# A change to a kernel

A Trainium2 kernel in Tile for eight cores. Each change is traced through the code before it is run; then its result is given, and at the end why.

## The inputs

From the reference program:

~~~python
kernel_name = 'mk_adj_resnorm_d4_adj_r2_2b5698'
~~~

The reference program's inputs, by name, type and shape, before any split over the cores:

~~~text
x: bfloat16 [2048, 64]
adj: bfloat16 [2048, 2048]
L0_gnn_theta: bfloat16 [2]
L0_gnn_W: bfloat16 [64, 64]
L0_gnn_b: bfloat16 [64]
L1_gnn_t: bfloat16 [1]
L2_gnn_W: bfloat16 [128, 64]
L2_gnn_b: bfloat16 [64]
L3_gnn_weight: bfloat16 [64, 64]
~~~

## The kernel

This version passes the check below.

~~~python
from concourse import mybir
import concourse.bass as bass
F32 = mybir.dt.float32
BF = mybir.dt.bfloat16
F16 = mybir.dt.float16
U32 = mybir.dt.uint32
AF = mybir.ActivationFunctionType
ALU = mybir.AluOpType
ET = mybir.EngineType
X = mybir.AxisListType.X
EPS = 1e-5
HALVES = ((0, 64), (64, 128))
def input_shard_spec():
    return {}
def group_slots(eng, pid):
    g = pid // 2
    h1, h0 = g // 2, g % 2
    return [eng.snap(e) for e in (g, h1 * 2 + (1 - h0), (1 - h1) * 2 + h0, (1 - h1) * 2 + (1 - h0))]
def kernel(tc, ins, outs):
    nc = tc.nc
    with tc.sbuf_pool(name="sb", bufs=1) as sb, tc.psum_pool(name="pm", bufs=1) as pm, tc.psum_pool(
        name="px", bufs=2
    ) as px, tc.manual_schedule(engines={ET.PE, ET.DVE, ET.Activation, ET.Pool, ET.SP}):
        _body(tc, nc, ins, outs, sb, pm, px)
def _body(tc, nc, ins, outs, sb, pm, px):
    adj, x, out = ins["adj"], ins["x"], outs[0]
    V, S, G, T = nc.vector, nc.scalar, nc.gpsimd, nc.tensor
    cdr = nc.dram_tensor("cdr", [2, 2048], F32)
    tbl = nc.dram_tensor("tbl", [2048, 256], F16)
    def tl(shape, dt, name):
        return sb.tile(shape, dt, name=name)
    pv = nc.vector.partition_id()
    vg = group_slots(nc.vector, pv)
    vr = [nc.vector.snap(e * 2) for e in vg]
    vown = [nc.vector.snap(pv % 2 * 2 + t) for t in range(2)]
    vsib = [nc.vector.snap(2 - pv % 2 * 2 + t) for t in range(2)]
    wr = tl([64, 3, 64], BF, "wr")
    w0 = tl([64, 64], BF, "w0")
    xo = tl([128, 2, 64], BF, "xo")
    th = tl([128, 2], BF, "th")
    S.dma_start(out=th[:], in_=ins["L0_gnn_theta"][:].unsqueeze(0).broadcast_to([128, 2]))
    S.dma_start(out=wr[:, 2, :], in_=ins["L3_gnn_weight"][:, :])
    ones = tl([128, 128], F32, "ones")
    G.memset(ones[:], 1.0)
    idf = tl([128, 128], F32, "idf")
    G.affine_select(out=idf[:], in_=ones[:], compare_op=ALU.is_equal, fill=0.0, base=0, pattern=[[-1, 128]], channel_multiplier=1)
    G.dma_start(out=wr[:, 0:2, :], in_=ins["L2_gnn_W"][:, :].rearrange("(h k) f -> k h f", k=64))
    G.dma_start(out=w0[:], in_=ins["L0_gnn_W"][:, :])
    gz = tl([128, 8], U32, "gz")
    for i in range(8):
        G.memset(gz[:, i : i + 1], 256 * i)
    e1 = tl([128, 1], F32, "e1")
    G.memset(e1[:], EPS)
    E = tl([128, 2, 128, 4], F16, "E")
    G.memset(E[:], 0.0)
    bb0 = tl([128, 64], BF, "bb0")
    bb2 = tl([128, 64], BF, "bb2")
    zb = tl([128, 512], BF, "zb")
    V.memset(zb[:], 0.0)
    idb = tl([128, 128], BF, "idb")
    V.tensor_copy(idb[:], idf[:])
    idh = tl([128, 128], F16, "idh")
    V.tensor_copy(idh[:], idf[:])
    xg = tl([128, 4], U32, "xg")
    for i in range(4):
        V.tensor_copy(xg[:, i : i + 1], gz[:, bass.ds(vr[i], 1)])
    cen = tl([64, 64], F16, "cen")
    V.tensor_scalar(cen[:], idf[0:64, 0:64], -1.0 / 64, None, op0=ALU.add)
    wcat = tl([64, 256], F16, "wcat")
    V.tensor_copy(wcat[:, 0:64], idf[0:64, 0:64])
    ps = nc.sync.partition_id()
    sg = group_slots(nc.sync, ps)
    sown = nc.sync.snap(ps % 2 * 2)
    ssib = nc.sync.snap(2 - ps % 2 * 2)
    adv = adj[:, :].rearrange("(a q) c -> a q c", q=4)
    Ao = [tl([128, 2, 512], BF, f"Ao{c}") for c in range(4)]
    As = [tl([128, 2, 512], BF, f"As{c}") for c in range(4)]
    Ag = [tl([128, 12, 512], BF, f"Ag{c}") for c in range(4)]
    def load(dst, g, q, n, c):
        nc.sync.dma_start(out=dst, in_=adv[bass.ds(sg[g] * 128, 128), q if n == 4 else bass.ds(q, n), bass.ds(sg[c] * 512, 512)])
    def load_rows(c, g, q, n):
        k = 4 * (g - 1) + q
        load(Ag[c][:, k : k + n, :], g, slice(0, 4) if n == 4 else q, n, c)
    def gate(dst):
        G.memset(dst, 0.0)
    for c in range(4):
        load(Ao[c][:], 0, sown, 2, c)
    nc.sync.dma_start(out=xo[:], in_=x[:, :].rearrange("(a q) f -> a q f", q=4)[bass.ds(sg[0] * 128, 128), bass.ds(sown, 2), :])
    load(As[0][:], 0, ssib, 2, 0)
    for q in range(3):
        load_rows(0, 1, q, 1)
    dall = tl([128, 8, 2], F32, "dall")
    vall = tl([128, 8, 2], F32, "vall")
    call = tl([128, 8, 2], F32, "call")
    Yall = [tl([128, 8, 64], F16, f"Yall{t}") for t in range(2)]
    Y3all = [tl([128, 8, 64], F16, f"Y3all{t}") for t in range(2)]
    oall = tl([128, 8, 2, 64], BF, "oall")
    shared = [dall[:], vall[:], call[:], tbl[:, :], Yall[0][:], Yall[1][:], Y3all[0][:], Y3all[1][:], oall[:]]
    with tc.collective(replica_groups=[list(range(8))], shared_outs=shared, sems=10) as cc:
        def bcast(i, dst, src, pat):
            cc.remote_dma_broadcast_einops(dst[:], src[:], remote_sem=cc.sems[i], repeat=pat)
            cc.wait_inc(cc.sems[i], 16, acquire=[dst[:]])
        tg = tl([128, 2], F32, "tg")
        S.activation(tg[:], th[:], AF.Sigmoid)
        t0i = tl([128, 1, 128], F32, "t0i")
        S.activation(t0i[:, 0, :], idf[:], AF.Copy, scale=tg[:, 0:1])
        warm = tl([128, 1], F32, "warm")
        S.activation(warm[:], e1[:], AF.Abs_reciprocal_sqrt)
        def fill(n, nm):
            pf = pm.tile([128, 512], F32, name=nm)
            for _ in range(n):
                T.matmul(pf[:], lhsT=zb[:, 0:128], rhs=zb[:], start=True, stop=True, skip_group_check=True)
        AT = [tl([128, 4, 256], BF, f"AT{g}") for g in range(4)]
        rs = tl([128, 2, 4], F32, "rs")
        junks = [tl([128, 512], BF, f"junk{i}") for i in range(4)]
        wc = tl([64, 256], F16, "wc")
        w0c = tl([64, 256], F16, "w0c")
        w3t = tl([64, 64], F16, "w3t")
        xT = tl([64, 2, 128], BF, "xT")
        tm = tl([128, 2, 256], F16, "tm")
        fill(4, "pm00")
        pz = pm.tile([64, 64], BF, name="pm10")
        T.transpose(pz[:], wr[:, 2, :], idb[0:64, 0:64])
        fill(1, "pm00")
        V.tensor_copy(wcat[:, 64:128], wr[:, 1, :])
        V.tensor_copy(wcat[:, 128:192], wr[:, 0, :])
        V.tensor_copy(w3t[:], pz[:])
        p1 = pm.tile([64, 64], F32, name="pm01")
        T.matmul(p1[:], lhsT=w3t[:], rhs=cen[:], start=True, stop=True)
        dmine = tl([128, 2], F32, "dmine")
        for g in range(4):
            pool, nm = (px, "px") if g < 2 else (pm, f"pm2{g % 2}")
            pt = pool.tile([128, 4, 2, 128], BF, name=nm)
            for q in range(4):
                for it in range(2):
                    T.transpose(pt[:, q, it, :], Ao[g][:, it, q::4], idb[:])
            for t in range(2):
                V.tensor_scalar(junks[2 * (g % 2) + t][:], Ao[g][:, t, :], 1.0, None, op0=ALU.mult, op1=ALU.add, accum_out=rs[:, t, g : g + 1])
            if g == 0:
                V.tensor_copy(wcat[:, 192:256], p1[:])
            if g == 3:
                V.tensor_reduce(dmine[:], rs[:], axis=X, op=ALU.add)
                bcast(0, dall, dmine, "R p f -> S p R f")
                gate(Ag[0][:, 3, 0:1])
                load_rows(0, 1, 3, 1)
                for gg in (2, 3):
                    for q2 in range(4):
                        load_rows(0, gg, q2, 1)
                load(As[1][:], 0, ssib, 2, 1)
                load_rows(1, 1, 0, 2)
            S.copy(AT[g][:], pt[:].rearrange("p a b c -> p a (b c)"))
            if g == 1:
                p1 = pm.tile([64, 256], F32, name="pm11")
                T.matmul(p1[:], lhsT=cen[:], rhs=wcat[:], start=True, stop=True)
                S.copy(wc[:], p1[:])
        Bo = tl([128, 2, 256], F16, "Bo")
        B = tl([128, 14, 256], F16, "B")
        rdo = tl([128, 2], F32, "rdo")
        V.reciprocal(rdo[:], dmine[:])
        rto = tl([128, 2], F32, "rto")
        for t in range(2):
            u = 1 - t
            V.tensor_scalar(Bo[:, t : t + 1, 128 * u : 128 * u + 128], AT[0][:, bass.ds(vown[t], 1), 128 * u : 128 * u + 128], rdo[:, t : t + 1], tg[:, 1:2], op0=ALU.mult, op1=ALU.mult)
        p3 = px.tile([64, 2, 128], BF, name="px")
        for t in range(2):
            T.transpose(p3[:, t, :], xo[:, t, :], idb[:])
        fill(3, "pm00")
        P = [[None, None] for _ in range(4)]
        for c in range(3):
            for t in range(2):
                P[c][t] = pm.tile([128, 512], F32, name=f"pm{c}{t}")
        def rows(c, kt, c0=0, c1=512):
            return As[c][:, kt, c0:c1] if kt < 2 else Ag[c][:, kt - 2, c0:c1]
        def own(c, ts=((0, 1), (1, 0), (0, 0), (1, 1))):
            for kt, t in ts:
                T.matmul(P[c][t][:], lhsT=Bo[:, kt, 128 * t : 128 * t + 128], rhs=Ao[c][:, kt, :], start=kt != t, stop=False, skip_group_check=True)
        def chunk(c, ts, k0, k1=14):
            for kt in range(k0, k1):
                for t in ts:
                    T.matmul(P[c][t][:], lhsT=B[:, kt, 128 * t : 128 * t + 128], rhs=rows(c, kt), start=False, stop=kt == 13, skip_group_check=True)
        for c in range(3):
            own(c, ((0, 1), (1, 0)))
        p2 = px.tile([64, 256], F32, name="px")
        T.matmul(p2[:], lhsT=w0[:], rhs=wc[:], start=True, stop=True)
        ri = tl([128, 16], F32, "ri")
        drel = tl([128, 16], F32, "drel")
        for i in range(4):
            V.tensor_copy(drel[:, 4 * i : 4 * i + 4], dall[:, bass.ds(vr[i], 2), :].rearrange("p s t -> p (s t)"))
        V.reciprocal(ri[:], drel[:])
        dinv = tl([128, 16], F32, "dinv")
        S.activation(dinv[:], drel[:], AF.Abs_reciprocal_sqrt)
        rdt = tl([128, 16], F32, "rdt")
        V.tensor_scalar(rdt[:], ri[:], tg[:, 1:2], None, op0=ALU.mult)
        def mkb_act(k0, k1):
            for kt in range(k0, k1):
                S.activation(B[:, kt, :], AT[(kt + 2) // 4][:, (kt + 2) % 4, :], AF.Copy, scale=rdt[:, kt + 2 : kt + 3])
        def mkb(k0, k1):
            for kt in range(k0, k1):
                V.tensor_scalar(B[:, kt, :], AT[(kt + 2) // 4][:, (kt + 2) % 4, :], rdt[:, kt + 2 : kt + 3], None, op0=ALU.mult)
        def rel(src, name):
            r = tl([128, 16], F32, name)
            for i in range(4):
                V.tensor_copy(r[:, 4 * i : 4 * i + 4], src[:, bass.ds(vr[i], 2), :].rearrange("p s t -> p (s t)"))
            return r
        def hilo(src, name):
            hl = tl([128, 2, 16], BF, name)
            V.tensor_copy(hl[:, 0, :], src)
            V.tensor_tensor(hl[:, 1, :], src, hl[:, 0, :], op=ALU.subtract)
            return hl
        def matvec(hl, name):
            p = px.tile([128, 2, 2], F32, name="px")
            for kt in range(16):
                for t in range(2):
                    T.matmul(p[:, t, :], lhsT=AT[kt // 4][:, kt % 4, 128 * t : 128 * t + 128], rhs=hl[:, :, kt], start=(kt == 0 and t == 0), stop=(kt == 15), skip_group_check=True)
            r = tl([128, 2], F32, name)
            V.tensor_reduce(r[:], p[:], axis=X, op=ALU.add)
            return r
        V.tensor_scalar(rto[:], rdo[:], tg[:, 1:2], None, op0=ALU.mult)
        dhl = hilo(dinv[:], "dhl")
        for t in range(2):
            V.scalar_tensor_tensor(Bo[:, t : t + 1, 128 * t : 128 * t + 128], AT[0][:, bass.ds(vown[t], 1), 128 * t : 128 * t + 128], rto[:, t : t + 1], t0i[:], op0=ALU.mult, op1=ALU.add)
        rsb = tl([128, 2], F32, "rsb")
        V.tensor_copy(rsb[:], rdt[:, bass.ds(vsib[0], 2)])
        for t in range(2):
            V.tensor_scalar(B[:, t : t + 1, :], AT[0][:, bass.ds(vsib[t], 1), :], rsb[:, t : t + 1], None, op0=ALU.mult)
        q1 = matvec(dhl, "q1")
        mkb(2, 4)
        vm = tl([128, 2], F32, "vm")
        V.tensor_tensor(vm[:], q1[:], rdo[:], op=ALU.mult)
        bcast(1, vall, vm, "R p f -> S p R f")
        gate(Ag[1][:, 2, 0:1])
        G.dma_start(out=bb0[:], in_=ins["L0_gnn_b"][:].unsqueeze(0).broadcast_to([128, 64]))
        G.dma_start(out=bb2[:], in_=ins["L2_gnn_b"][:].unsqueeze(0).broadcast_to([128, 64]))
        for gg, q in ((1, 2), (2, 0), (2, 2)):
            load_rows(1, gg, q, 2)
        for c in range(3):
            own(c, ((0, 0), (1, 1)))
        mkb_act(10, 14)
        S.copy(xT[:], p3[:])
        S.copy(w0c[:], p2[:])
        mkb(4, 10)
        dg = tl([128, 2, 128], F16, "dg")
        for t in range(2):
            V.tensor_copy(E[:, t, :, bass.ds(vown[t], 1)], idb[:].unsqueeze(2))
        for t in range(2):
            S.activation(dg[:, t, :], idf[:], AF.Copy, scale=dmine[:, t : t + 1])
        chunk(0, (0, 1), 0, 3)
        dio = tl([128, 2], F32, "dio")
        S.activation(dio[:], dmine[:], AF.Abs_reciprocal_sqrt)
        z1 = tl([128, 2], F32, "z1")
        V.tensor_scalar(z1[:], q1[:], tg[:, 0:1], None, op0=ALU.mult)
        vhl = hilo(rel(vall, "vrel")[:], "vhl")
        q2 = matvec(vhl, "q2")
        z2 = tl([128, 2], F32, "z2")
        V.scalar_tensor_tensor(z2[:], q2[:], tg[:, 1:2], z1[:], op0=ALU.mult, op1=ALU.add)
        z3 = tl([128, 2], F32, "z3")
        V.tensor_tensor(z3[:], z2[:], dio[:], op=ALU.mult)
        z4 = tl([128, 2], F32, "z4")
        V.scalar_tensor_tensor(z4[:], z3[:], 1.0, dmine[:], op0=ALU.add, op1=ALU.mult)
        ic = tl([128, 2], F32, "ic")
        cm = tl([128, 2], F32, "cm")
        S.activation(cm[:], z4[:], AF.Abs_reciprocal_sqrt)
        bcast(2, call, cm, "R p f -> S p R f")
        gate(Ag[1][:, 8, 0:1])
        for q in (0, 2):
            load_rows(1, 3, q, 2)
        nc.sync.dma_start(out=cdr[0, :].rearrange("(r p t) -> p r t", p=128, t=2), in_=call[:])
        nc.sync.dma_start(out=cdr[1, :].rearrange("(g p q) -> p g q", p=128, q=4), in_=call[:].rearrange("p (g s) t -> p g (s t)", s=2))
        cb = [tl([128, 512], F32, f"cb{c}") for c in range(4)]
        load(As[2][:], 0, ssib, 2, 2)
        for gg in range(1, 3):
            load_rows(2, gg, 0, 4)
        for c in range(4):
            h = c // 3
            nc.sync.dma_start(out=cb[c][:], in_=cdr[h : h + 1, bass.ds(sg[c] * 512, 512)].broadcast_to([128, 512]))
        load_rows(2, 3, 0, 4)
        load(As[3][:], 0, ssib, 2, 3)
        for gg in range(1, 4):
            load_rows(3, gg, 0, 4)
        V.reciprocal(ic[:], cm[:])
        chunk(0, (0, 1), 3)
        for t in range(2):
            T.matmul(P[0][t][:], lhsT=dg[:, t, :], rhs=E[:, t, :, :].rearrange("p a b -> p (a b)"), start=False, stop=True, skip_group_check=True)
        p4 = px.tile([128, 2, 256], F32, name="px")
        for t in range(2):
            T.matmul(p4[:, t, :], lhsT=xT[:, t, :], rhs=w0c[:], start=True, stop=True)
        S.copy(tm[:], p4[:])
        tall = tbl[:, :].rearrange("(r p t) f -> p r t f", p=128, t=2)
        inc = cc.remote_dma_broadcast_einops(tall, tm[:], remote_sem=cc.sems[3], repeat="R p t f -> S p R t f")
        cc.wait_inc(cc.sems[3], inc, acquire=[tall])
        th3 = tl([128, 4, 256], F16, "th3")
        nc.sync.dma_start(out=th3[:].rearrange("p (s t) f -> p s (t f)", s=2), in_=tbl[:, :].rearrange("(r p t) f -> p r (t f)", p=128, t=2)[:, bass.ds(sg[3] * 2, 2), :])
        ATa = tl([128, 8, 2, 256], BF, "ATa")
        for i in range(4):
            V.tensor_copy(ATa[:, bass.ds(vr[i], 2), :, :], AT[i][:].rearrange("p (s t) i -> p s t i", s=2))
        xb = tl([128, 2, 64], F32, "xb")
        V.tensor_tensor(xb[:], xo[:], bb0[:].unsqueeze(1).broadcast_to([128, 2, 64]), op=ALU.add)
        xi0 = tl([128, 2, 64], F16, "xi0")
        for t in range(2):
            V.tensor_scalar(xi0[:, t, :], xb[:, t, :], ic[:, t : t + 1], None, op0=ALU.mult)
        chunk(1, (0, 1), 0)
        p5 = px.tile([64, 2, 128], F16, name="px")
        for t in range(2):
            T.transpose(p5[:, t, :], xi0[:, t, :], idh[:])
        xiT = tl([64, 2, 128], F16, "xiT")
        S.copy(xiT[:], p5[:])
        eb = tl([128, 2], F32, "eb")
        V.tensor_scalar(eb[:], z4[:], EPS * EPS / 0.81, None, op0=ALU.mult)
        dgr = tl([128, 2], F32, "dgr")
        V.tensor_scalar(dgr[:], dmine[:], 1.0, 1.0, op0=ALU.add, op1=ALU.max)
        fl = tl([128, 2], F32, "fl")
        V.tensor_tensor(fl[:], dgr[:], dgr[:], op=ALU.mult)
        V.tensor_scalar(fl[:], fl[:], 1e-24, None, op0=ALU.mult)
        W = [tl([128, 2048], F32, f"W{t}") for t in range(2)]
        cv = [tl([128, 24], F32, f"cv{t}") for t in range(2)]
        ev = [tl([128, 24], F32, f"ev{t}") for t in range(2)]
        Gt = [tl([128, 4, 256], F16, f"G{t}") for t in range(2)]
        v8 = [tl([128, 8], F32, f"v8{t}") for t in range(2)]
        xi = [tl([128, 8], U32, f"xi{t}") for t in range(2)]
        xr = [tl([128, 8], U32, f"xr{t}") for t in range(2)]
        def scaled(c, t):
            V.tensor_tensor(
                W[t][:, 512 * c : 512 * c + 512].rearrange("p (s k t) -> p s k t", s=2, t=2),
                P[c][t][:].rearrange("p (k s t) -> p s k t", s=2, t=2),
                cb[c][:].rearrange("p (s k t) -> p s k t", s=2, t=2),
                op=ALU.mult,
            )
        def topk(c, t):
            V.max(cv[t][:, 8 * c : 8 * c + 8], W[t][:, 512 * c : 512 * c + 512])
        def early(t):
            V.max(v8[t][:], cv[t][:])
            V.max_index(xr[t][:], v8[t][:], W[t][:, 0:1536])
            V.tensor_tensor(xi[t][:, 0:4], xr[t][:, 0:4], xg[:, 0:1].broadcast_to([128, 4]), op=ALU.bitwise_xor)
            V.tensor_copy(ev[t][:, 0:4], v8[t][:, 0:4])
            for m in range(4):
                G.indirect_dma_start(out=Gt[t][:, m, :], out_offset=None, in_=tbl[:, :], in_offset=bass.IndirectOffsetOnAxis(ap=xi[t][:, m : m + 1], axis=0))
        for c in (0, 1):
            for t in range(2):
                scaled(c, t)
            for t in range(2):
                topk(c, t)
        for t in range(2):
            chunk(2, (t,), 0)
            scaled(2, t)
            topk(2, t)
            early(t)
        PIECES = (((0, 256), (256, 256)), ((0, 384), (384, 128)))
        Q = [[pm.tile([128, n], F32, name=f"pm{h}{t}") for h, (o, n) in enumerate(PIECES[t])] for t in range(2)]
        x2 = tl([128, 2, 64], F32, "x2")
        ztd = tl([128, 2, 64], F32, "ztd")
        x23 = tl([128, 2, 64], F32, "x23")
        Y = [tl([128, 64], F16, f"Y{t}") for t in range(2)]
        sx = tl([128, 2], F32, "sx")
        junkf = [tl([128, 64], F32, f"junkf{i}") for i in range(4)]
        rr = [tl([128, 1], F32, f"rr{t}") for t in range(2)]
        def half(t, h, k0=0, k1=16):
            o, n = PIECES[t][h]
            for kt in range(k0, min(k1, 2)):
                T.matmul(Q[t][h][:], lhsT=Bo[:, kt, 128 * t : 128 * t + 128], rhs=Ao[3][:, kt, o : o + n], start=kt == 0, stop=False, skip_group_check=True)
            for kt in range(max(k0 - 2, 0), k1 - 2):
                T.matmul(Q[t][h][:], lhsT=B[:, kt, 128 * t : 128 * t + 128], rhs=rows(3, kt, o, o + n), start=False, stop=(kt == 13), skip_group_check=True)
        def cand(t, h):
            o, n = PIECES[t][h]
            V.tensor_tensor(W[t][:, 1536 + o : 1536 + o + n], Q[t][h][:], cb[3][:, o : o + n], op=ALU.mult)
            V.max(ev[t][:, 4 + 8 * h : 12 + 8 * h], W[t][:, 1536 + o : 1536 + o + n])
        pu = [None, None]
        def l0pre(t):
            pu[t] = pm.tile([128, 256], F32, name=f"pm2{t}")
            T.matmul(pu[t][:], lhsT=xiT[:, t, :], rhs=wc[:], start=True, stop=False)
        def l0a(t, eng):
            f8 = sb.tile([128, 8], F32, name=f"f8{t}")
            V.max(f8[:], ev[t][:, 0:20])
            thr = f8[:, 3:4]
            we = sb.tile([128, 4], F32, name=f"we{t}")
            if eng is V:
                V.scalar_tensor_tensor(we[:], ev[t][:, 0:4], thr, ev[t][:, 0:4], op0=ALU.is_ge, op1=ALU.mult)
            else:
                G.tensor_scalar(we[:], ev[t][:, 0:4], thr, None, op0=ALU.is_ge)
                G.tensor_tensor(we[:], we[:], ev[t][:, 0:4], op=ALU.mult)
            M = sb.tile([128, 512], F16, name=f"M{t}")
            for h in range(2):
                w = W[t][:, 1536 + 256 * h : 1792 + 256 * h]
                V.scalar_tensor_tensor(M[:, 256 * h : 256 * h + 256], w, thr, w, op0=ALU.is_ge, op1=ALU.mult)
            dw = sb.tile([128, 4, 128], F16, name=f"dw{t}")
            for m in range(4):
                S.activation(dw[:, m, :], idh[:], AF.Copy, scale=we[:, m : m + 1])
            return M, dw
        def l0t(t, M, copy):
            pt = px.tile([128, 4, 128], F16, name="px")
            for k in range(4):
                T.transpose(pt[:, k, :], M[:, k::4], idh[:])
            MT = sb.tile([128, 4, 128], F16, name=f"MT{t}")
            copy(MT[:, 0:2, :], pt[:, 0:2, :])
            copy(MT[:, 2:4, :], pt[:, 2:4, :])
            return MT
        def l0pe(t, MT, dw):
            for m in range(4):
                T.matmul(pu[t][:], lhsT=dw[:, m, :], rhs=Gt[t][:, m, :], start=False, stop=False)
            for k in range(4):
                T.matmul(pu[t][:], lhsT=MT[:, k, :], rhs=th3[:, k, :], start=False, stop=(k == 3))
        def l0b(t):
            u = pu[t]
            ss = sb.tile([128, 1], F32, name=f"ss{t}")
            ja = sb.tile([128, 64], F32, name=f"ja{t}")
            S.activation(ja[:], u[:, 0:64], AF.Square, scale=((0.81 + EPS) / 64 / 0.81) ** 0.5, accum_out=ss[:])
            S.activation(rr[t][:], ss[:], AF.Abs_reciprocal_sqrt, bias=eb[:, t : t + 1])
            V.tensor_scalar(Y[t][:], u[:, 64:128], rr[t][:], None, op0=ALU.mult)
            bcast(4 + t, Yall[t], Y[t], "R p f -> S p R f")
        def l0z(t):
            u = pu[t]
            V.scalar_tensor_tensor(ztd[:, t, :], u[:, 128:192], rr[t][:], bb2[:], op0=ALU.mult, op1=ALU.add)
            V.scalar_tensor_tensor(ztd[:, t, :], ztd[:, t, :], dgr[:, t : t + 1], Y[t][:], op0=ALU.mult, op1=ALU.add)
            V.tensor_copy(zh[:, t, 0, :], ztd[:, t, :])
            V.tensor_tensor(zh[:, t, 1, :], ztd[:, t, :], zh[:, t, 0, :], op=ALU.subtract)
        def l0x(t):
            u = pu[t]
            S.activation(x2[:, t, :], u[:, 0:64], AF.Copy, scale=rr[t][:])
            S.activation(x23[:, t, :], u[:, 192:256], AF.Copy, scale=rr[t][:])
            S.activation(junkf[t][:], x2[:, t, :], AF.Square, scale=0.125, accum_out=sx[:, t : t + 1])
        zh = tl([128, 2, 2, 64], BF, "zh")
        for h in range(2):
            half(0, h)
            cand(0, h)
        M0, dw0 = l0a(0, V)
        half(1, 0, 0, 12)
        MT0 = l0t(0, M0, S.copy)
        half(1, 0, 12)
        l0pre(0)
        cand(1, 0)
        half(1, 1)
        l0pre(1)
        cand(1, 1)
        l0pe(0, MT0, dw0)
        M1, dw1 = l0a(1, G)
        fill(2, "pm00")
        MT1 = l0t(1, M1, V.tensor_copy)
        l0b(0)
        l0pe(1, MT1, dw1)
        l0z(0)
        l0b(1)
        l0z(1)
        l0x(0)
        l0x(1)
        pa = pm.tile([128, 2, 64], F32, name="pm10")
        def agg(p, t, k, rhs, first, last):
            T.matmul(p[:, t, :], lhsT=ATa[:, k // 2, k % 2, 128 * t : 128 * t + 128], rhs=rhs, start=first, stop=last, skip_group_check=True)
        for r in range(8):
            for t in range(2):
                agg(pa, t, 2 * r, Yall[0][:, r, :], r + t == 0, False)
        fill(3, "pm00")
        for t in range(2):
            for r in range(8):
                agg(pa, t, 2 * r + 1, Yall[1][:, r, :], False, False)
        for h in range(2):
            T.matmul(pa[:], lhsT=idb[:], rhs=zh[:, :, h, :], start=False, stop=h == 1, skip_group_check=True)
        q = tl([128, 2, 64], F16, "q")
        qa = tl([128, 2], F32, "qa")
        qb = tl([128, 2], F32, "qb")
        qc = tl([128, 2], F32, "qc")
        sxe = tl([128, 2], F32, "sxe")
        V.tensor_scalar(sxe[:], sx[:], EPS, None, op0=ALU.add)
        for t in range(2):
            V.tensor_scalar(q[:, t, :], pa[:, t, :], 0.0, 0.0, op0=ALU.max, op1=ALU.add, accum_out=qc[:, t : t + 1])
        k1 = tl([128, 2], F32, "k1")
        V.scalar_tensor_tensor(k1[:], qc[:], 1.0 / 4096, qc[:], op0=ALU.mult, op1=ALU.mult)
        for t in range(2):
            V.scalar_tensor_tensor(junkf[t][:], q[:, t, :], 1.0, q[:, t, :], op0=ALU.mult, op1=ALU.mult, accum_out=qa[:, t : t + 1])
        pq = px.tile([64, 2, 128], F16, name="px")
        for t in range(2):
            T.transpose(pq[:, t, :], q[:, t, :], idh[:])
        qT = tl([64, 2, 128], F16, "qT")
        S.copy(qT[:], pq[:])
        pw = px.tile([128, 2, 64], F32, name="px")
        for t in range(2):
            T.matmul(pw[:, t, :], lhsT=qT[:, t, :], rhs=wc[:, 192:256], start=(t == 0), stop=True, skip_group_check=True)
        rn = tl([128, 2], F32, "rn")
        am = tl([128, 2], F32, "am")
        V.tensor_tensor(am[:], qa[:], fl[:], op=ALU.max)
        S.activation(rn[:], am[:], AF.Abs_reciprocal_sqrt)
        k2 = tl([128, 2], F32, "k2")
        V.scalar_tensor_tensor(k2[:], qa[:], 1.0 / 64, k1[:], op0=ALU.mult, op1=ALU.subtract)
        for t in range(2):
            V.scalar_tensor_tensor(junkf[2 + t][:], q[:, t, :], 2.0 / 64, x2[:, t, :], op0=ALU.mult, op1=ALU.mult, accum_out=qb[:, t : t + 1])
        k3 = tl([128, 2], F32, "k3")
        r3 = tl([128, 2], F32, "r3")
        for t in range(2):
            V.scalar_tensor_tensor(k3[:, t : t + 1], k2[:, t : t + 1], rn[:, t : t + 1], qb[:, t : t + 1], op0=ALU.mult, op1=ALU.add)
        for t in range(2):
            S.activation(r3[:, t : t + 1], k3[:, t : t + 1], AF.Abs_reciprocal_sqrt, scale=rn[:, t : t + 1], bias=sxe[:, t : t + 1])
        y3f = tl([128, 2, 64], F32, "y3f")
        for t in range(2):
            V.scalar_tensor_tensor(y3f[:, t, :], pw[:, t, :], rn[:, t : t + 1], x23[:, t, :], op0=ALU.mult, op1=ALU.add)
        Y3 = [tl([128, 64], F16, f"Y3{t}") for t in range(2)]
        for t in range(2):
            V.tensor_scalar(Y3[t][:], y3f[:, t, :], r3[:, t : t + 1], None, op0=ALU.mult)
            bcast(6 + t, Y3all[t], Y3[t], "R p f -> S p R f")
        u3 = tl([128, 2, 64], F32, "u3")
        for t in range(2):
            V.scalar_tensor_tensor(u3[:, t, :], q[:, t, :], rn[:, t : t + 1], x2[:, t, :], op0=ALU.mult, op1=ALU.add)
        mu = tl([128, 2], F32, "mu")
        V.scalar_tensor_tensor(mu[:], qc[:], 1.0 / 64, rn[:], op0=ALU.mult, op1=ALU.mult)
        x3 = tl([128, 2, 64], F16, "x3")
        for t in range(2):
            V.tensor_scalar(x3[:, t, :], u3[:, t, :], mu[:, t : t + 1], r3[:, t : t + 1], op0=ALU.subtract, op1=ALU.mult)
        fill(8, "pm00")
        pb = pm.tile([128, 2, 64], F32, name="pm11")
        T.matmul(pb[:], lhsT=idh[:], rhs=x3[:], start=True, stop=False, skip_group_check=True)
        for u in range(2):
            for t in range(2):
                for r in range(8):
                    agg(pb, t, 2 * r + u, Y3all[u][:, r, :], False, u == 1 and r == 7)
        gs = tl([128, 2], F32, "gs")
        S.activation(junkf[0][:], pb[:, 0, :], AF.Square, scale=0.125, accum_out=gs[:, 0:1])
        S.activation(junkf[1][:], pb[:, 1, :], AF.Square, scale=0.125, accum_out=gs[:, 1:2])
        gr = tl([128, 2], F32, "gr")
        S.activation(gr[:], gs[:], AF.Abs_reciprocal_sqrt, bias=e1[:])
        o = tl([128, 2, 64], BF, "o")
        V.tensor_scalar(o[:, 0, :], pb[:, 0, :], gr[:, 0:1], None, op0=ALU.mult)
        V.tensor_scalar(o[:, 1, :], pb[:, 1, :], gr[:, 1:2], None, op0=ALU.mult)
        for h, (a, b) in enumerate(HALVES):
            bcast(8 + h, oall[a:b], o[a:b], "R p t f -> S p R t f")
    for h, (a, b) in enumerate(HALVES):
        (nc.sync, nc.scalar)[h].dma_start(
            out=out[:, :].rearrange("(g p q) f -> p g (q f)", p=128, q=4)[a:b],
            in_=oall[a:b].rearrange("p (g s) t f -> p g (s t f)", s=2),
        )
~~~

## The check

Each version is built for the chip and then run in the instruction-level simulator with its race detector on. The run must end, and the outputs must be finite and agree with the reference within bounds. A version can fail by a data race, a semaphore race, a deadlock, NaN or inf, wrong values, a read of memory that it has not written, or a refusal by the build. The simulator fills memory that was never written with NaN and refuses most reads of bytes that still belong to an earlier tile. Tile gives a tile its slot at its first write; tiles of one tag take their slots in the order in which the code first writes them, while other ready work may be reordered; a deadlock over slots is found when the kernel is built.

## Change 1, to the kernel above

~~~diff
--- before.py
+++ after.py
@@ -180,8 +180,6 @@
                     T.matmul(P[c][t][:], lhsT=B[:, kt, 128 * t : 128 * t + 128], rhs=rows(c, kt), start=False, stop=kt == 13, skip_group_check=True)
         for c in range(3):
             own(c, ((0, 1), (1, 0)))
-        p2 = px.tile([64, 256], F32, name="px")
-        T.matmul(p2[:], lhsT=w0[:], rhs=wc[:], start=True, stop=True)
         ri = tl([128, 16], F32, "ri")
         drel = tl([128, 16], F32, "drel")
         for i in range(4):
@@ -228,16 +226,25 @@
         vm = tl([128, 2], F32, "vm")
         V.tensor_tensor(vm[:], q1[:], rdo[:], op=ALU.mult)
         bcast(1, vall, vm, "R p f -> S p R f")
+        p2 = px.tile([64, 256], F32, name="px")
+        T.matmul(p2[:], lhsT=w0[:], rhs=wc[:], start=True, stop=True)
+        for c in range(3):
+            own(c, ((0, 0), (1, 1)))
+        p4 = px.tile([128, 2, 256], F32, name="px")
+        for t in range(2):
+            T.matmul(p4[:, t, :], lhsT=xT[:, t, :], rhs=w0c[:], start=True, stop=True)
+        S.copy(xT[:], p3[:])
+        S.copy(w0c[:], p2[:])
+        S.copy(tm[:], p4[:])
+        tall = tbl[:, :].rearrange("(r p t) f -> p r t f", p=128, t=2)
+        inc = cc.remote_dma_broadcast_einops(tall, tm[:], remote_sem=cc.sems[3], repeat="R p t f -> S p R t f")
+        cc.wait_inc(cc.sems[3], inc, acquire=[tall])
         gate(Ag[1][:, 2, 0:1])
         G.dma_start(out=bb0[:], in_=ins["L0_gnn_b"][:].unsqueeze(0).broadcast_to([128, 64]))
         G.dma_start(out=bb2[:], in_=ins["L2_gnn_b"][:].unsqueeze(0).broadcast_to([128, 64]))
         for gg, q in ((1, 2), (2, 0), (2, 2)):
             load_rows(1, gg, q, 2)
-        for c in range(3):
-            own(c, ((0, 0), (1, 1)))
         mkb_act(10, 14)
-        S.copy(xT[:], p3[:])
-        S.copy(w0c[:], p2[:])
         mkb(4, 10)
         dg = tl([128, 2, 128], F16, "dg")
         for t in range(2):
@@ -268,12 +275,14 @@
         nc.sync.dma_start(out=cdr[1, :].rearrange("(g p q) -> p g q", p=128, q=4), in_=call[:].rearrange("p (g s) t -> p g (s t)", s=2))
         cb = [tl([128, 512], F32, f"cb{c}") for c in range(4)]
         load(As[2][:], 0, ssib, 2, 2)
-        for gg in range(1, 3):
-            load_rows(2, gg, 0, 4)
+        load_rows(2, 1, 0, 4)
+        crow = tl([1, 4, 512], F32, "crow")
         for c in range(4):
             h = c // 3
-            nc.sync.dma_start(out=cb[c][:], in_=cdr[h : h + 1, bass.ds(sg[c] * 512, 512)].broadcast_to([128, 512]))
-        load_rows(2, 3, 0, 4)
+            nc.sync.dma_start(out=crow[:, c, :], in_=cdr[h : h + 1, bass.ds(sg[c] * 512, 512)])
+            G.partition_broadcast(cb[c][:], crow[:, c, :])
+        for gg in range(2, 4):
+            load_rows(2, gg, 0, 4)
         load(As[3][:], 0, ssib, 2, 3)
         for gg in range(1, 4):
             load_rows(3, gg, 0, 4)
@@ -281,13 +290,6 @@
         chunk(0, (0, 1), 3)
         for t in range(2):
             T.matmul(P[0][t][:], lhsT=dg[:, t, :], rhs=E[:, t, :, :].rearrange("p a b -> p (a b)"), start=False, stop=True, skip_group_check=True)
-        p4 = px.tile([128, 2, 256], F32, name="px")
-        for t in range(2):
-            T.matmul(p4[:, t, :], lhsT=xT[:, t, :], rhs=w0c[:], start=True, stop=True)
-        S.copy(tm[:], p4[:])
-        tall = tbl[:, :].rearrange("(r p t) f -> p r t f", p=128, t=2)
-        inc = cc.remote_dma_broadcast_einops(tall, tm[:], remote_sem=cc.sems[3], repeat="R p t f -> S p R t f")
-        cc.wait_inc(cc.sems[3], inc, acquire=[tall])
         th3 = tl([128, 4, 256], F16, "th3")
         nc.sync.dma_start(out=th3[:].rearrange("p (s t) f -> p s (t f)", s=2), in_=tbl[:, :].rearrange("(r p t) f -> p r (t f)", p=128, t=2)[:, bass.ds(sg[3] * 2, 2), :])
         ATa = tl([128, 8, 2, 256], BF, "ATa")
@@ -422,9 +424,9 @@
             half(0, h)
             cand(0, h)
         M0, dw0 = l0a(0, V)
-        half(1, 0, 0, 12)
+        half(1, 0, 0, 14)
         MT0 = l0t(0, M0, S.copy)
-        half(1, 0, 12)
+        half(1, 0, 14)
         l0pre(0)
         cand(1, 0)
         half(1, 1)
@@ -441,6 +443,7 @@
         l0z(1)
         l0x(0)
         l0x(1)
+        fill(3, "pm00")
         pa = pm.tile([128, 2, 64], F32, name="pm10")
         def agg(p, t, k, rhs, first, last):
             T.matmul(p[:, t, :], lhsT=ATa[:, k // 2, k % 2, 128 * t : 128 * t + 128], rhs=rhs, start=first, stop=last, skip_group_check=True)
~~~

### Trace

1. The diff, in order.
 - Hunk 1 removes `p2` (tag `px`) and its matmul from behind the first `own` loop.
 - Hunk 2, behind `bcast(1, ...)`, places `p2`, the second `own` loop, `p4` (tag `px`) with its two matmuls, the copies into `xT`, `w0c` and `tm`, and the `tbl` broadcast on `cc.sems[3]`. The old places of `own` and of the two copies go.
 - Hunk 3 alters the queue order of the `Ag[2]` and `cb` loads, adds `crow` [1, 4, 512] F32, and replaces four broadcast DMAs by a row DMA plus `G.partition_broadcast`.
 - Hunk 4 removes the old `p4`, `tm` and `tbl` lines.
 - Hunk 5 moves the split of `half(1, 0, ...)` from 12 to 14.
 - Hunk 6 adds `fill(3, "pm00")` ahead of `pa`.

2. Removal of the early `p2`. Its matmul reads `w0` and `wc`. `w0` is written by a Pool DMA at the start, `wc` by `S.copy(wc[:], p1[:])` in the g == 1 trip. Both writes still precede the new place. The order of first writes under tag `px` changes, however: formerly pt0, pt1, p3, p2, q1's `p`, q2's `p`, p4; now pt0, pt1, p3, q1's `p`, p2, p4, q2's `p`.

3. Slots of tag `px`, `bufs=2`, by hand. pt0 takes slot 0 and pt1 slot 1; each is freed by its `S.copy(AT[g][:], ...)`. p3 takes slot 0. q1's `p` takes slot 1, written by 32 matmuls, and freed by `V.tensor_reduce(r[:], p[:], ...)`. p2 takes slot 1 after that reduce. So when p4 is first written, slot 0 holds p3 and slot 1 holds p2.

4. What frees those two? The only reader of p3 is `S.copy(xT[:], p3[:])`. The only reader of p2 is `S.copy(w0c[:], p2[:])`. Both lines now stand after the p4 matmuls in the code. Standing later is not by itself fatal: the copies run on ScalarE and the matmuls on TensorE, and the engines have separate instruction streams. In the kernel before the change, q1's `p` likewise had to await a later copy of p3. That copy depended on nothing from q1, so it could run.

5. Are the copies free to run here? The p4 matmuls are `T.matmul(p4[:, t, :], lhsT=xT[:, t, :], rhs=w0c[:], start=True, stop=True)`. For t = 0 this reads `xT[:, 0, :]` and all of `w0c`; for t = 1, `xT[:, 1, :]` and `w0c` again. `xT` and `w0c` are single tiles made by `tl` in the pool with `bufs=1`. A search for earlier writers: `xT` appears before this place only in its `tl(...)` line, and so does `w0c`. No write comes before the read in code order.

6. The recorded dependencies follow code order. The matmuls have no producer for `xT` and `w0c`, so no read-after-write edge holds them back. The following `S.copy(xT[:], p3[:])` writes bytes that the matmuls read, so it takes a write-after-read edge and comes after both matmuls. `S.copy(w0c[:], p2[:])` takes the same edge through `w0c`.

7. The cycle. The first p4 matmul needs a `px` slot. Slot 0 comes free only after the `xT` copy, slot 1 only after the `w0c` copy. Each of those copies waits for the p4 matmuls. Neither slot can ever come free, on any schedule. Reordering ready work does not help, since neither side becomes ready.

8. Is there a competing outcome from the same lines? If p4 did obtain a slot, the matmuls would read `xT` and `w0c` with no contents, which is a read of memory never written. With slots given at first write, these tiles also have no slot when read. Whether the builder objects to such a read while recording it is not shown. The slot cycle is met while the build allocates, before the simulator executes anything.

9. The moved `tbl` broadcast. `tm` is written by `S.copy(tm[:], p4[:])` before it is sent, and `wait_inc(cc.sems[3], inc, acquire=[tall])` still precedes both the `th3` load and the `tbl` gathers in `early`. `sems[3]` keeps one user. Nothing further arises there beyond the contents of `p4`.

10. `crow` and `partition_broadcast`. The row DMA writes `crow[0, c, 0:512]` for c = 0..3, disjoint ranges of 2048 bytes, and the broadcast reads the same range. Source and destination are in SBUF, so Pool's lack of a PSUM port is not touched. `cb[c]` is full width and written before `scaled` reads it. The Trainium skill does not say more of this instruction's operand rules; the ordering is Tile's from the accesses. `crow` reserves 8192 bytes per partition; several slots' sizes are visible, but this is small beside the tables, and the earlier finding does not depend on it.

11. `half(1, 0, 0, 14)`: the first loop gives kt 0 and 1, the second kt 0..11 of `B`. `half(1, 0, 14)`: the first loop is empty, the second covers kt 12 and 13, with stop at 13. That is 16 products in all, each once, with a single start at kt = 0.

12. `fill(3, "pm00")` after `l0x(1)`: an earlier `fill(2, "pm00")` already follows the reads of `Q[0][0]` by `cand(0, 0)`, so the new tile only follows another unread fill tile. That closes it.

13. Weighing. The certain fault is the order in hunk 2: the p4 matmuls come before the copies that make their operands. It yields two readings of one mistake, a slot cycle over `px` and a read of unwritten tiles. The cycle p4 → p3/p2 release → copies → p4 holds on every schedule and would be met during the build, ahead of any simulated read. The forecast is a deadlock, with the unwritten read as the main alternative.

Verdict before the run: it deadlocks (chance of passing: 3 in 100).

### Result

The version deadlocked.

~~~text
concourse.bass_interp.DeadlockException: Deadlock detected!
Tile px_381 (needed by I-382, InstMatmult from kernel.py::235) is waiting for a slot of tag 'px' (without tag= or offset=, a tile's tag is its name) of pool 'px' (bufs=2); all of that tag's slots are held by px_292, px_373.
If the tiles on a line above must be live at the same time, raise bufs= for their tag or give some of them another tag.
Core 0, ins I-383, InstMatmult from kernel.py::235 deadlocked waiting for instruction I-382, InstMatmult from kernel.py::235 to start in instruction I-383
Core 0, ins I-384, InstTensorCopy from kernel.py::236 deadlocked waiting for instruction I-383, InstMatmult from kernel.py::235 to complete in instruction I-384
Core 0, ins I-384, InstTensorCopy from kernel.py::236 deadlocked waiting for instruction I-382, InstMatmult from kernel.py::235 to complete in instruction I-384
Core 0, ins I-385, InstTensorCopy from kernel.py::237 deadlocked waiting for instruction I-383, InstMatmult from kernel.py::235 to complete in instruction I-385
Core 0, ins I-385, InstTensorCopy from kernel.py::237 deadlocked waiting for instruction I-382, InstMatmult from kernel.py::235 to complete in instruction I-385
Core 0, ins I-385, InstTensorCopy from kernel.py::237 deadlocked waiting for instruction I-384, InstTensorCopy from kernel.py::236 to start in instruction I-385
Core 0, ins I-386, InstTensorCopy from kernel.py::238 deadlocked waiting for instruction I-383, InstMatmult from kernel.py::235 to complete in instruction I-386
Core 0, ins I-386, InstTensorCopy from kernel.py::238 deadlocked waiting for instruction I-382, InstMatmult from kernel.py::235 to complete in instruction I-386
Core 0, ins I-386, InstTensorCopy from kernel.py::238 deadlocked waiting for instruction I-385, InstTensorCopy from kernel.py::237 to start in instruction I-386
Core 0, ins I-387, InstRemoteDMABroadcastHostgenTriggerAnt from kernel.py::240 deadlocked waiting for instr
~~~

## Why change 1 failed

Another version passed the same check. Against the failing version:

~~~diff
--- before.py
+++ after.py
@@ -228,13 +228,13 @@
         bcast(1, vall, vm, "R p f -> S p R f")
         p2 = px.tile([64, 256], F32, name="px")
         T.matmul(p2[:], lhsT=w0[:], rhs=wc[:], start=True, stop=True)
+        S.copy(xT[:], p3[:])
+        S.copy(w0c[:], p2[:])
         for c in range(3):
             own(c, ((0, 0), (1, 1)))
         p4 = px.tile([128, 2, 256], F32, name="px")
         for t in range(2):
             T.matmul(p4[:, t, :], lhsT=xT[:, t, :], rhs=w0c[:], start=True, stop=True)
-        S.copy(xT[:], p3[:])
-        S.copy(w0c[:], p2[:])
         S.copy(tm[:], p4[:])
         tall = tbl[:, :].rearrange("(r p t) f -> p r t f", p=128, t=2)
         inc = cc.remote_dma_broadcast_einops(tall, tm[:], remote_sem=cc.sems[3], repeat="R p t f -> S p R t f")
~~~

Tag `px` has `bufs=2`. When `p4` is first written, both slots are held, by `px_292` and `px_373` in the message; by the code's order of first writes these are `p3` and `p2`, since `p3` keeps its slot until its copy and `p2` takes the slot that the reduce of q1's `p` freed. The waiting tile `px_381` is needed by I-382, the first `T.matmul(p4[:, t, :], lhsT=xT[:, t, :], rhs=w0c[:], ...)`.

`p3` is released by its only reader, `S.copy(xT[:], p3[:])`, and `p2` by `S.copy(w0c[:], p2[:])`. The change puts both copies after the `p4` matmuls. Those matmuls read `xT` and `w0c`, so each copy overwrites what an earlier instruction reads and must wait for it: the message has I-384 and I-385 waiting for I-382 and I-383 to complete. Matmul waits for slot, slot for copy, copy for matmul. The message shows both kinds of wait: a third tile waits while both slots of its tag are held, and the copies wait for the matmuls to complete; that the second wait is a later write held behind an earlier read follows from the code.

The repair moves the two copies between the `p2` matmul and the `own` loop. They then depend only on `p3` and `p2`, free both slots, and give the matmuls their operands. This cures the order, and does not merely silence the check. In the original kernel the copies also stood before `p4`.

On a chip. The build stops while the instructions are being ordered, so no program exists and nothing reaches a chip.

The trace in hindsight. The forecast was right, and by the real cause. Steps 4 to 7 decided it: who frees the two slots, and the write-after-read edge from the matmuls to the copies.



Step 8 left open whether the build refuses the read of the unwritten `xT` and `w0c` first; the result settles that the slot deadlock came first. The passing version has no such read, since its copies precede the matmuls. Step 10 left open the operand rules of `partition_broadcast`; the passing version keeps that line, so the check accepts it in the simulator. Steps 11 and 12 closed edits that the passing version also keeps.

To carry over. When a block that reads tiles is hoisted past the copies that fill them, check that each copy still stands before its reader, and that at least one slot of the reader's pool tag can be freed without waiting for that reader.
